# A change to a kernel

A Trainium2 kernel in raw Bass. Each change is traced through the code before it is run; then its result is given, and at the end why.

## The inputs

From the reference program:

~~~python
kernel_name = 'mk_flamingo_gated_d1_seqx_r2_90e205'
~~~

The reference program's inputs, by name, type and shape:

~~~text
x: float32 [4, 1024, 512]
ctx_1024: float32 [4, 1024, 512]
mask_Bx1xSxS2_ik1: int32 [4, 1, 1024, 1024]
g_xattn: float32 [1]
g_ffn: float32 [1]
L0_xattn_adj: float32 [1024, 1024]
L0_xattn_Wq: float32 [512, 512]
L0_xattn_bq: float32 [512]
L0_xattn_Wk: float32 [512, 512]
L0_xattn_bk: float32 [512]
L0_xattn_Wv: float32 [512, 512]
L0_xattn_bv: float32 [512]
L0_xattn_Wo: float32 [512, 512]
L0_xattn_bo: float32 [512]
L0_ffn_cn_w1: float32 [512, 512]
L0_ffn_cn_b1: float32 [512]
L0_ffn_cn_w2: float32 [512, 256]
L0_ffn_cn_b2: float32 [256]
L0_ffn_cn_w3: float32 [256, 128]
L0_ffn_cn_b3: float32 [128]
L0_ffn_cn_w4: float32 [128, 1]
L0_ffn_cn_b4: float32 [1]
L0_ffn_gc_w1: float32 [512, 256]
L0_ffn_gc_b1: float32 [256]
L0_ffn_gc_w2: float32 [256, 128]
L0_ffn_gc_b2: float32 [128]
L0_ffn_gc_w3: float32 [128, 1]
L0_ffn_gc_b3: float32 [1]
L0_ffn_adaptive_range: float32 [1]
~~~

## The kernel

This version passes the check below. Parts that the changes do not touch are left out, as marked.

~~~python
from contextlib import ExitStack
from dataclasses import dataclass
from typing import Any
import numpy as np
import concourse.bass as bass
from concourse import mybir
P = 128
F32 = mybir.dt.float32
F32R = mybir.dt.float32r
I32 = mybir.dt.int32
ALU = mybir.AluOpType
ACT = mybir.ActivationFunctionType
B, S, E, H = 4, 1024, 512, 16
D = E // H
TOK = B * S
ET = E // P
HPG = P // D
CH = 512
NCH = TOK // CH
TT = CH // P
EPS = 1e-5
BASE_COUPLING = 0.1
INV_SQRT_D = float(np.float32(1.0) / np.sqrt(np.float32(D)))
QB = 256
# ... lines 25 to 28 left out
SB_FIRST, SB_END = 16512, 229344
SB_AM = SB_FIRST + 512
SB_V0 = SB_AM + 32768
SB_K0 = SB_V0 + 4096
SB_Q0 = SB_K0 + 16384
SB_Q1 = SB_Q0 + 4096
# ... lines 35 to 40 stand in the diff
        return
# ... lines 42 to 46 left out
class Placer:
    def __init__(self, nc, offset, end):
        self.nc, self.offset, self.end = nc, offset, end
    def __call__(self, name, shape, dt=F32):
        size = 4 * int(np.prod(shape[1:]))
        at, self.offset = self.offset, self.offset + (size + 31) // 32 * 32
        assert self.offset <= self.end, (name, self.offset, self.end)
        return self.nc.alloc_sbuf_tensor_at(name, shape, dt, offset=at)
@dataclass
class Weighted:
# ... lines 57 to 60 left out
    o_all: Any
    rinv_all: Any
    parts: Any
    o_stored: Any
    rinv_stored: Any
# ... lines 66 to 71 stand in the diff
    sp.wait_ge(w.step, 5 * n)
# ... lines 73 to 75 left out
    at = b * S + half * CH
# ... lines 77 to 93 left out
def store_weighted(sp, w, n):
# ... lines 95 to 98 left out
    for part, tile in enumerate((w.hi, w.lo)):
        sp.dma_start(w.parts[part, g * P:(g + 1) * P, at:at + CH], tile[:]).then_inc(w.stored, 16)
def make_identity(pool, ident, filled, ready):
    pool.memset(ident[:], 0.0).then_inc(filled, 1)
    pool.wait_ge(filled, 1)
    pool.affine_select(out=ident[:], in_=ident[:], compare_op=ALU.not_equal, fill=1.0,
                       base=0, pattern=[[-1, P]], channel_multiplier=1).then_inc(ready, 1)
def three_pass(pe, acc, w_hi, w_lo, r_hi, r_lo, first, last):
# ... lines 107 to 115 stand in the diff
        w_hi = sb("p_w_hi", [P, 3, ET, E], F32R)
        w_lo = sb("p_w_lo", [P, 3, ET, E], F32R)
        x_raw = sb("p_x_raw", [P, TT, E])
        c_raw = sb("p_c_raw", [P, ET, CH])
        c_hi = sb("p_c_hi", [P, ET, CH], F32R)
        c_lo = sb("p_c_lo", [P, ET, CH], F32R)
        xn = sb("p_xn", [P, TT, E])
        xT_hi = sb("p_xT_hi", [P, ET, CH], F32R)
        xT_lo = sb("p_xT_lo", [P, ET, CH], F32R)
        out_hi = sb("p_out_hi", [P, ET, CH], F32R)
        out_lo = sb("p_out_lo", [P, ET, CH], F32R)
        v_out = sb("p_v_out", [P, TT, E])
        bv_rows = sb("p_bv_rows", [P, E])
        bias_q = sb("p_bias_q", [P, ET])
        bias_k = sb("p_bias_k", [P, ET])
        stats = sb("p_stats", [P, TT, 6])
        mv = sb("p_mv", [P, TT, 2])
        var_eps = sb("p_var_eps", [P, TT])
        rstd = sb("p_rstd", [P, TT])
        minus_half = sb("p_minus_half", [P, TT])
        acc = ctx.enter_context(nc.psum_tensor("p_acc", [P, 4, CH], F32))
# ... lines 137 to 142 stand in the diff
        wk_tile_loaded = [sem(f"p_wk_tile_loaded{t}") for t in range(ET)]
# ... lines 144 to 151 left out
        mv_ready = sem("p_mv_ready")
        var_ready = sem("p_var_ready")
# ... lines 154 to 160 left out
        hi_ready = sem("p_hi_ready")
# ... lines 162 to 218 left out
        def _(sp):
            for t in range(ET):
                sp.dma_start(c_raw[:, t, :], ctxT[0, t * P:(t + 1) * P, :]).then_inc(c_tile_loaded[t], 16)
            with nc.allow_non_contiguous_dma(reason="a bias of one element per partition"):
# ... lines 223 to 228 stand in the diff
                        return parts[part, m * P:(m + 1) * P, ds(c * CH, CH)]
                    sp.wait_ge(hi_ready, 2 * ET * c + h0 + m + 1)
                    sp.dma_start(tile(0), out_hi[:, m, :].bitcast(F32)).then_inc(stored[m], 16)
                    sp.wait_ge(acc_read, NACC * c + n0 + m + 1 + 4)
                    sp.dma_start(tile(1), out_lo[:, m, :].bitcast(F32)).then_inc(stored[m], 16)
# ... lines 234 to 278 left out
        def _(act):
# ... lines 280 to 297 left out
            def high_parts(c, n0, bias):
                for m in range(4):
                    wait(act, stored[m], 64 * c + (32 if n0 else 0))
                    act.wait_ge(acc_ready, NACC * c + n0 + m + 1)
                    act.activation(out_hi[:, m, :], acc[:, (n0 + m) % 4, :], ACT.Identity,
                                   bias=bias[:, m:m + 1]).then_inc(hi_ready, 1)
# ... lines 304 to 310 left out
                high_parts(c, 8, bias_q)
# ... lines 312 to 317 stand in the diff
            dve.sem_inc(acc_read, 4)
# ... lines 319 to 359 left out
            def chunk(c, more):
# ... lines 361 to 365 left out
                for m in range(4):
                    dve.wait_ge(acc_ready, NACC * c + 4 + m + 1)
                    dve.tensor_tensor(v_out[:, m, :], acc[:, m, :], bv_rows[:], ALU.add).then_inc(acc_read, 1)
# ... lines 369 to 373 left out
            chunk(0, True)
# ... lines 375 to 381 stand in the diff
    UG = UB * NQB
# ... lines 383 to 394 left out
    with ExitStack() as ctx:
        def sem(name):
            return ctx.enter_context(nc.semaphore(name))
        q_st1 = Placer(nc, SB_Q1, SB_WO)("a_q_st1", [P, HPG, QB], F32R)
        masks = Placer(nc, SB_WO, SB_ST)
        m_raw = masks("a_m_raw", [P, 2, S], I32)
        adj_raw = masks("a_adj_raw", [P, 2, S])
# ... lines 402 to 408 stand in the diff
        neg = sb("a_neg", [P, 2, S])
        prob = sb("a_prob", [P, NPROB, S])
# ... lines 411 to 417 stand in the diff
        rinvT = sb("a_rinvT", [UG, P])
        sc_ps = ctx.enter_context(nc.psum_tensor("a_sc_ps", [P, 2, S], F32))
# ... lines 420 to 423 left out
        v_loaded = [sem(f"a_v_loaded{n}") for n in range(2)]
# ... lines 425 to 431 stand in the diff
        wo_loaded = sem("a_wo_loaded")
# ... lines 433 to 474 left out
        def _(sp):
# ... lines 476 to 483 stand in the diff
                sp.wait_ge(v_stored, 32 * (b + 1))
                sp.dma_start(v_sb[g % 2][:], v_all[b * S:(b + 1) * S, g * P:(g + 1) * P].rearrange("(t p) f -> p t f", p=P)
                             ).then_inc(v_loaded[g % 2], 16)
            def store_o(n):
                b, g, qb = n // BPB, n // NQB % GPB, n % NQB
                sp.wait_ge(o_ready, n + 2)
                sp.dma_start(weighted.o_all[g * P:(g + 1) * P, b * S + qb * QB:b * S + (qb + 1) * QB], o_sb[:, n % 2]).then_inc(o_stored[n % 2], 16)
# ... lines 491 to 507 left out
            def load_wo():
                sp.wait_ge(weighted.stored, 32 * WO_BEHIND)
                sp.dma_start(wo_raw[:], WoT.rearrange("(t p) f -> p t f", p=P)).then_inc(wo_loaded, 16)
            load_x(0)
            for t in range(NG * NQB):
# ... lines 513 to 515 left out
                if qb == 1 and G + 1 < NG:
# ... lines 517 to 522 stand in the diff
                if t + 2 in X_SLOTS:
                    store_x(X_SLOTS.index(t + 2))
                if weighted_at(t + 2) is not None:
                    store_weighted(sp, weighted, weighted_at(t + 2))
# ... lines 527 to 542 left out
        def _(pool):
# ... lines 544 to 559 left out
            def minus_infinity(b, t):
                pool.wait_ge(m_loaded[t % 2], 16 * (KT // 2 * (b - 1) + t // 2 + 1))
                pool.tensor_scalar(m_raw[:, t % 2, :].bitcast(F32), m_raw[:, t % 2, :], 0.0, -BIG,
                                   ALU.is_equal, ALU.mult).then_inc(big_ready, 1)
            def add_adj(b, t):
# ... lines 565 to 568 left out
# ... lines 569 to 577 stand in the diff
                pool.tensor_scalar(wo_t[:], wo_raw[:], SPLITTER, 0.0, ALU.mult, ALU.add).then_inc(wo_step, 1)
# ... lines 579 to 581 left out
                pool.tensor_tensor(wo_hi[:], wo_t[:], wo_d[:], ALU.subtract).then_inc(wo_step, 1)
                pool.wait_ge(wo_step, 3)
                pool.tensor_tensor(wo_lo[:], wo_raw[:], wo_hi[:].bitcast(F32), ALU.subtract).then_inc(wo_step, 1)
            def load_first_attention():
                pool.wait_ge(sc_ready, UG * (NG - 1))
                pool.wait_ge(weighted.stored, 32 * 2 * GPB)
                for part, tile in enumerate((X0_hi, X0_lo)):
                    pool.dma_start(tile[:], weighted.parts[part, :, 0:CH].rearrange("(t p) s -> p t s", p=P)).then_inc(X0_loaded, 16)
            for n in range(1, SLOTS):
                G, qb = n // NQB, n % NQB
                b = G // GPB
                if G < NG:
# ... lines 594 to 600 left out
                    if masks:
# ... lines 602 to 605 left out
                        if qb == NQB - 1:
# ... lines 607 to 612 stand in the diff
                    load_first_attention()
                if weighted_at(n) is not None:
                    split_weighted(pool, weighted, weighted_at(n))
# ... lines 616 to 686 left out
        def _(act):
            def read_transposes(p, r):
# ... lines 689 to 695 left out
# ... lines 696 to 703 stand in the diff
# ... lines 704 to 724 left out
# ... lines 725 to 732 stand in the diff
# ... lines 733 to 751 left out
            def step(p, r):
# ... lines 753 to 759 left out
                dve.tensor_tensor_reduce(out=neg[:, r % 2, :], in0=sc_ps[:, r % 2, :], in1=am[:, 2 * qb + qt, :],
                                         scale=-1.0, scalar=3.4e38, op0=ALU.add, op1=ALU.min,
# ... lines 762 to 768 left out
            for k in range(DVE_LAG, 0, -1):
# ... lines 770 to 777 stand in the diff
    GPB = H // HPG
# ... lines 779 to 785 stand in the diff
            return ctx.enter_context(nc.semaphore(name))
# ... lines 787 to 807 stand in the diff
# ... lines 808 to 811 left out
        def x_before(b):
            return xn if at_start(b) else x_rows
        x1 = [low(f"f_x1_{j}", [P, TT, E]) for j in range(NJ)]
        w2 = low("f_w2", [P, ET, F2])
        xn = [sb(f"f_xn{j}", [P, TT, E]) for j in range(NJ)]
        A = [sb("f_A0", [P, ET, CH]), w1_raw]
        Bt = [sb(f"f_B{j}", [P, ET, CH]) for j in range(NJ)]
        u = [sb(f"f_u{j}", [P, ET, CH]) for j in range(NJ)]
        h2 = [sb(f"f_h2_{j}", [P, 2, CH]) for j in range(NJ)]
        gw1 = h2[0][:].rearrange("p m (t f) -> p (m t) f", f=F2)
        gw2 = h2[1][:, 0, 0:2 * F3].rearrange("p (t f) -> p t f", f=F3)
        coef = sb("f_coef", [P, NJ, CH])
# ... lines 824 to 828 left out
        mv = sb("f_mv", [P, TT, 2])
        var_eps = sb("f_var_eps", [P, TT])
        neg_mean = sb("f_neg_mean", [P, TT])
        rstd = sb("f_rstd", [P, TT])
        shift = sb("f_shift", [P, TT])
        minus_half = sb("f_minus_half", [P, TT])
        sums = sb("f_sums", [P, NJ, ET])
        total = sb("f_total", [P, ET])
        g1 = sb("f_g1", [P, 2])
        g2 = sb("f_g2", [P, 1])
        g_tanh = sb("f_g_tanh", [P, 1])
        base = sb("f_base", [P, 1])
        cols = sb("f_cols", [P, NJ, 2 * TT])
        neg_cols = sb("f_neg_cols", [P, NJ, TT])
# ... lines 843 to 858 stand in the diff
        gw_loaded = sem("f_gw_loaded")
        o_ready = sem("f_o_ready")
        x1_ready = sem("f_x1_ready")
        stats_ready = sem("f_stats_ready")
        mv_ready = sem("f_mv_ready")
        var_ready = sem("f_var_ready")
# ... lines 865 to 881 left out
        g2_ready = sem("f_g2_ready")
        gz3_ready = sem("f_gz3_ready")
        g3_ready = sem("f_g3_ready")
        base_ready = sem("f_base_ready")
# ... lines 886 to 888 left out
        h1_ready = sem("f_h1_ready")
        z2_ready = sem("f_z2_ready")
        h2_ready = sem("f_h2_ready")
        z3_ready = sem("f_z3_ready")
        h3_ready = sem("f_h3_ready")
        z4_ready = sem("f_z4_ready")
        t_ready = sem("f_t_ready")
        coef_step = sem("f_coef_step")
        cols_ps_ready = sem("f_cols_ps_ready")
        cols_ready = sem("f_cols_ready")
# ... lines 899 to 949 left out
        def _(pool):
            def load_attention(b, j):
                wait(pool, product_ready, 4 * ET * (NJ * (b - 1) + j + 1) if b else 0)
                pool.wait_ge(weighted.stored, 32 * 2 * GPB * (b + 1))
                for part, tile in enumerate((X_hi[j], X_lo[j])):
# ... lines 955 to 970 stand in the diff
            def split_pair(b, j, pair):
# ... lines 972 to 974 left out
# ... lines 975 to 983 stand in the diff
                pool.tensor_tensor(shift[:], neg_mean[:], rstd[:], ALU.mult).then_inc(shift_ready, 1)
# ... lines 985 to 999 left out
        def _(pe):
            def project(b, j, s):
                k = NJ * TT * b + TT * j + s
                if j > 0:
                    pe.wait_ge(x1_ready, k - TT + 1)
                for t in range(ET):
                    if s == 0 and t == 0:
                        pe.wait_ge(X_loaded[j], 32 * (b + 1))
                    last = three_pass(pe, acc[:, s, :], X_hi[j][:, t, s * P:(s + 1) * P], X_lo[j][:, t, s * P:(s + 1) * P],
                                      wo_hi[:, t, :], wo_lo[:, t, :], t == 0, t == ET - 1)
                last.then_inc(o_ready, 1)
# ... lines 1011 to 1046 left out
            def global_layer2(b):
                pe.wait_ge(g1_ready, b + 1)
                for t in range(2):
                    last = pe.matmul(z4[:, 1, 2:3], gw2[:, t, :], g1[:, t:t + 1], start=t == 0, stop=t == 1)
# ... lines 1051 to 1057 stand in the diff
                    if j == 0:
# ... lines 1059 to 1061 left out
                for t in tiles:
                    pe.wait_ge(h1_ready, ET * k + t + 1)
# ... lines 1064 to 1067 left out
            def layer3(b, n, j):
                k = turn(b, n, j)
                for t in range(2):
                    pe.wait_ge(h2_ready, 2 * k + t + 1)
                    last = pe.matmul(tr[:, j, :], w3[:, t, :], h2[j][:, t, :], start=t == 0, stop=t == 1)
                last.then_inc(z3_ready, 1)
            def layer4(b, n, j):
                k = turn(b, n, j)
# ... lines 1076 to 1082 stand in the diff
                    last = pe.matmul(tr[:, j, 2 * s:2 * s + 2], alpha[:, j, s * P:(s + 1) * P], ident[:, 0:P:P // 2], start=True, stop=True)
                last.then_inc(cols_ps_ready, 1)
# ... lines 1085 to 1093 stand in the diff
                project(b, 1, 2)
                transpose_x(b, 0, 0)
                transpose_x(b, 0, 1)
                project(b, 1, 3)
# ... lines 1098 to 1104 left out
                first_layer(b, 0, 3)
# ... lines 1106 to 1112 stand in the diff
                global_layer2(b)
# ... lines 1114 to 1116 left out
                for k in range(NJ * CYCLES):
# ... lines 1118 to 1120 left out
                    if k == NJ * CYCLES - 1:
                        columns(b, 0)
# ... lines 1123 to 1125 left out
            batches(pe, batch)
# ... lines 1127 to 1142 stand in the diff
                    last = act.activation(xn[j][:, s, :], x1[j][:, s, :], ACT.Identity, scale=rstd[:, s:s + 1], bias=shift[:, s:s + 1])
                last.then_inc(xn_ready, 1)
            def split_x(b, j, pair):
                for place in (2 * pair, 2 * pair + 1):
                    t = ORDER[place]
                    act.wait_ge(xT_ready, ET * (NJ * b + j) + place + 1)
                    act.activation(X_hi[j][:, t, :], xT_bank(place), ACT.Copy, accum_out=sums[:, j, t:t + 1]).then_inc(xT_hi_ready, 1)
# ... lines 1150 to 1159 left out
            def read_own(b, j, m):
                n = ET * (NJ * b + j) + m
                for bank, target in enumerate((Bt, A)):
                    act.wait_ge(product_ready, 4 * n + bank + 1)
                    act.activation(target[j][:, m, :], acc[:, bank, :], ACT.Copy).then_inc(own_read, 1)
            def first_cycle_h1(b, j, m):
# ... lines 1166 to 1185 stand in the diff
                split_pair(b, 0, 0)
# ... lines 1187 to 1200 left out
                read_own(b, 1, 0)
# ... lines 1202 to 1208 stand in the diff
                read_own(b, 1, 2)
# ... lines 1210 to 1219 stand in the diff
                    between = k > 0 and (k - 1) // NJ < CYCLES - 1
# ... lines 1221 to 1228 left out
                    gate(b, n, j)
# ... lines 1230 to 1232 left out
            batches(act, batch)
# ... lines 1234 to 1247 stand in the diff
                dve.tensor_tensor(w1_lo[:, 0:2], w[:, 0:2], w1_hi[:, 0:2].bitcast(F32), ALU.subtract).then_inc(w1_lo_ready, 1)
                dve.wait_ge(w1_hi_ready, 4)
# ... lines 1250 to 1265 stand in the diff
                    last.then_inc(stats_ready, 1)
            def mean_var(b, j):
                k = NJ * b + j
                dve.wait_ge(stats_ready, k + 1)
# ... lines 1270 to 1275 stand in the diff
                    t = ORDER[place]
                    dve.wait_ge(xT_hi_ready, ET * k + place + 1)
                    if place == 2 * pair:
                        dve.wait_ge(pair_copied, 2 * k + pair + 1)
                    else:
                        dve.tensor_tensor(pair_raw[:, pair, :], pair_raw[:, pair, :], xT_bank(place), ALU.add).then_inc(pair_ready, 1)
                    dve.tensor_tensor(X_lo[j][:, t, :], xT_bank(place), X_hi[j][:, t, :].bitcast(F32), ALU.subtract).then_inc(xT_lo_ready, 1)
            def add_shared(b, j, m):
                n = ET * (NJ * b + j) + m
                for step, (target, op) in enumerate(((Bt, ALU.add), (A, ALU.add), (Bt, ALU.subtract), (A, ALU.add))):
# ... lines 1286 to 1290 left out
                    dve.tensor_tensor(target[j][:, m, :], target[j][:, m, :], acc[:, 2 + step // 2, :], op).then_inc(shared_read, 1)
            def coefficients(b, n, j):
                al, be, c = alpha[:, j, :], beta[:, j, :], coef[:, j, :]
                done = coef_steps(b, n, j) - (1, 4, 5)[n]
                dve.wait_ge(t_ready, turn(b, n, j) + 1)
# ... lines 1296 to 1304 stand in the diff
                    dve.tensor_tensor(be, be, c, ALU.add).then_inc(coef_step, 1)
                    dve.wait_ge(coef_step, done + 2)
                    dve.tensor_scalar(al, cross[:], -1.0, 1.0, ALU.mult, ALU.add).then_inc(coef_step, 1)
                else:
                    dve.tensor_tensor(c, c, al, ALU.mult).then_inc(coef_step, 1)
                    dve.wait_ge(coef_step, done + 3)
# ... lines 1311 to 1313 left out
            def mix(b, n, j):
# ... lines 1315 to 1322 left out
                def add(m):
# ... lines 1324 to 1327 left out
                    dve.tensor_tensor(u[j][:, m, :], u[j][:, m, :], other[j][:, m, :], ALU.add).then_inc(u_ready, 1)
                multiply(0)
                for m in range(1, ET):
                    multiply(m)
                    add(m - 1)
                add(ET - 1)
# ... lines 1334 to 1340 stand in the diff
            def finish(b, j, s):
                k = TT * (NJ * b + j) + s
                dve.scalar_tensor_tensor(u[j][:, s, :], xn[j][:, s, :], cols[:, j, 2 * s:2 * s + 1], x1[j][:, s, :], ALU.mult, ALU.add).then_inc(y_base, 1)
                dve.wait_ge(y_base, k + 1)
                for t in range(ET):
                    source, sign = ((2, 1), (3, -1), (0, -1), (1, 1))[t]
                    beta_s = cols[:, j, 2 * s + 1:2 * s + 2] if sign > 0 else neg_cols[:, j, s:s + 1]
                    last = dve.scalar_tensor_tensor(u[j][:, s, t * P:(t + 1) * P], xn[j][:, s, source * P:(source + 1) * P], beta_s,
                                                    u[j][:, s, t * P:(t + 1) * P], ALU.mult, ALU.add)
                last.then_inc(y_ready, 1)
            def batch(b, first, more):
                def finish_before(s):
                    if not first:
# ... lines 1354 to 1365 stand in the diff
                    prepare_weights()
                residual(b, 1, 0)
                finish_before(3)
# ... lines 1369 to 1380 left out
                dve.tensor_tensor(total[:], sums[:, 0, :], sums[:, 1, :], ALU.add).then_inc(total_ready, 1)
                add_shared(b, 0, 3)
                add_shared(b, 1, 0)
                add_shared(b, 1, 1)
# ... lines 1385 to 1391 stand in the diff
                    if n < CYCLES - 1:
# ... lines 1393 to 1404 left out
def gated_block(nc, x, ctxT, mask, adj, WqT, bq, WkT, bk, WvT, g_xattn, g_ffn, bv, WoT, bo, cn_w1, cn_b1, cn_w2, cn_b2, cn_w3, cn_b3,
# ... lines 1406 to 1408 left out
    q_parts = scratch("q_parts", (2, E, TOK))
    k_parts = scratch("k_parts", (2, E, TOK))
    v_all = scratch("v_all", (TOK, E))
# ... lines 1412 to 1414 left out
    x_bo = scratch("x_bo", (TOK, E))
    def at(offset, name, shape, dt=F32):
        return nc.alloc_sbuf_tensor_at(name, shape, dt, offset=offset)
    ident = at(SB_FIRST, "ident", [P, P])
    am = at(SB_AM, "am", [P, S // P, S])
    v_first = at(SB_V0, "v_first", [P, S // P, P])
    k_first = at(SB_K0, "k_first", [P, HPG, S], F32R)
    q_first = at(SB_Q0, "q_first", [P, HPG, QB], F32R)
    X0_hi, X0_lo = at(SB_K0, "X0_hi", [P, ET, CH], F32R), at(SB_K0 + 8192, "X0_lo", [P, ET, CH], F32R)
    w1_raw = at(SB_Q0, "w1_raw", [P, ET, E])
# ... lines 1425 to 1430 stand in the diff
        stored = [sem(f"qk_stored{m}") for m in range(ET)]
        v_stored = sem("v_stored")
        x_bo_stored = sem("x_bo_stored")
        w1_loaded = sem("w1_loaded")
        X0_loaded = sem("X0_loaded")
# ... lines 1436 to 1446 stand in the diff
    from concourse.bass_utils import run_bass_kernel_spmd
    arrays = dict(
        x=x.reshape(TOK, E), mask=mask_Bx1xSxS2_ik1.reshape(TOK, S), adj=L0_xattn_adj,
        ctxT=ctx_1024.reshape(NCH, CH, E).transpose(0, 2, 1),
        WqT=L0_xattn_Wq.T, WkT=L0_xattn_Wk.T, WvT=L0_xattn_Wv.T, WoT=L0_xattn_Wo.T,
        bq=L0_xattn_bq, bk=L0_xattn_bk, bv=L0_xattn_bv, bo=L0_xattn_bo, g_xattn=g_xattn, g_ffn=g_ffn,
        adaptive_range=L0_ffn_adaptive_range)
# ... lines 1454 to 1461 left out
~~~

## The check

Each version is built for the chip and then run in the instruction-level simulator with its race detector on. The run must end, and the outputs must be finite and agree with the reference within bounds. A version can fail by a data race, a semaphore race, a deadlock, NaN or inf, wrong values, a read of memory that it has not written, or a refusal by the build. The simulator fills memory that was never written with NaN and refuses most reads of bytes that still belong to an earlier tile.

## Change 1, to the kernel above

~~~diff
--- before.py
+++ after.py
@@ -35,6 +35,7 @@
 SB_WO = SB_Q1 + 4096
 SB_ST = SB_WO + 16384
 SB_REST = SB_ST + 8192
+SB_SMALL = SB_END - 1536
 ds = bass.ds
 def wait(eng, sem, value):
     if isinstance(value, int) and value <= 0:
@@ -66,6 +67,23 @@
     loaded: Any
     step: Any
     stored: Any
+@dataclass
+class Small:
+    gate_x: Any
+    gate_f: Any
+    b1: Any
+    b2: Any
+    b3: Any
+    gb1: Any
+    gb2: Any
+    half_b4: Any
+    half_gb3: Any
+    range_3: Any
+    range_7: Any
+    w4_col: Any
+    gw3_col: Any
+    w4: Any
+    gw3: Any
 def load_weighted(sp, w, n):
     G, half = n // 2, n % 2
     b, g = G // (H // HPG), G % (H // HPG)
@@ -107,9 +125,9 @@
     pe.matmul(acc, w_hi, r_hi, start=first, stop=False)
     pe.matmul(acc, w_lo, r_hi, start=False, stop=False)
     return pe.matmul(acc, w_hi, r_lo, start=False, stop=last)
-def project_phase(nc, x, ctxT, WqT, bq, WkT, bk, WvT, bv, adj, mask, q_parts, k_parts, v_all, ident, am, k_first, q_first, v_first, stored, v_stored):
+def project_phase(nc, x, ctxT, WqT, bq, WkT, bk, WvT, bv, adj, mask, q_parts, k_parts, v_all, ident, am, k_first, q_first, v_first, stored, v_stored, small, g_xattn, g_ffn):
     with ExitStack() as ctx:
-        sb = Placer(nc, SB_Q1, SB_END)
+        sb = Placer(nc, SB_Q1, SB_SMALL)
         def sem(name):
             return ctx.enter_context(nc.semaphore(name))
         stage = sb("p_stage", [P, 2, ET, E])
@@ -137,6 +155,7 @@
         x_t = ctx.enter_context(nc.psum_tensor("p_x_t", [P, ET, CH], F32))
         w_loaded = [sem(f"p_w_loaded{n}") for n in range(3)]
         b_loaded = sem("p_b_loaded")
+        gate_loaded = sem("p_gate_loaded")
         x_loaded = sem("p_x_loaded")
         c_loaded = sem("p_c_loaded")
         c_tile_loaded = [sem(f"p_c_tile_loaded{t}") for t in range(ET)]
@@ -223,6 +242,8 @@
                 sp.dma_start(bias_q[:], bq.rearrange("(t p) -> p t", p=P)).then_inc(b_loaded, 16)
                 sp.dma_start(bias_k[:], bk.rearrange("(t p) -> p t", p=P)).then_inc(b_loaded, 16)
                 sp.dma_start(bv_rows[:], bv.partition_broadcast(P)).then_inc(b_loaded, 16)
+                sp.dma_start(small.gate_x[:], g_xattn.partition_broadcast(P)).then_inc(gate_loaded, 16)
+                sp.dma_start(small.gate_f[:], g_ffn.partition_broadcast(P)).then_inc(gate_loaded, 16)
             def store_parts(c, parts, n0, h0):
                 for m in range(ET):
                     def tile(part):
@@ -312,6 +333,9 @@
             chunk(0, True)
             with act.Fori(1, NCH - 1) as c:
                 chunk(c, True)
+            act.wait_ge(gate_loaded, 32)
+            for gate in (small.gate_x, small.gate_f):
+                act.activation(gate[:], gate[:], ACT.Tanh)
             chunk(NCH - 1, False)
         @block.vector
         def _(dve):
@@ -375,7 +399,7 @@
             with dve.Fori(1, NCH - 1) as c:
                 chunk(c, True)
             chunk(NCH - 1, False)
-def attention_phase(nc, x, adj, mask, g_xattn, bo, WoT, cn_w1, q_parts, k_parts, v_all, ident, am, k_first, q_first, v_first, stored, v_stored,
+def attention_phase(nc, x, adj, mask, small, small_arrays, bo, WoT, cn_w1, q_parts, k_parts, v_all, ident, am, k_first, q_first, v_first, stored, v_stored,
                     weighted, x_bo, st_rows, x_bo_stored, wo_hi, wo_lo, w1_raw, w1_loaded, X0_hi, X0_lo, X0_loaded):
     NQB = S // QB
     UB = HPG * QB // P
@@ -402,7 +426,7 @@
         wo_raw = Placer(nc, SB_ST, SB_REST)("a_wo_raw", [P, TT, E])
         temps = Placer(nc, SB_WO, SB_ST)
         wo_d, wo_t = temps("a_wo_d", [P, TT, E]), temps("a_wo_t", [P, TT, E])
-        sb = Placer(nc, SB_REST, SB_END)
+        sb = Placer(nc, SB_REST, SB_SMALL)
         q_st = [q_first, q_st1] + [sb(f"a_q_st{n}", [P, HPG, QB], F32R) for n in range(2, NQB)]
         k_st = [k_first, sb("a_k_st1", [P, HPG, S], F32R)]
         v_sb = [v_first, sb("a_v1", [P, KT, P])]
@@ -411,7 +435,6 @@
         probT = sb("a_probT", [P, 2, HPG, KT, QB])
         o_sb = sb("a_o", [P, 2, QB])
         gated_bo = sb("a_gated_bo", [P, E])
-        gate_x = sb("a_gate_x", [P, 1])
         row_min = sb("a_row_min", [P, 2])
         row_sum = sb("a_row_sum", [P, 2, UG])
         rinv = sb("a_rinv", [P, P])
@@ -425,7 +448,8 @@
         adj_loaded = [sem(f"a_adj_loaded{n}") for n in range(2)]
         m_loaded = [sem(f"a_m_loaded{n}") for n in range(2)]
         bo_loaded = sem("a_bo_loaded")
-        gate_ready = sem("a_gate_ready")
+        small_loaded = sem("a_small_loaded")
+        small_halved = sem("a_small_halved")
         bo_ready = sem("a_bo_ready")
         st_loaded = sem("a_st_loaded")
         bo_added = sem("a_bo_added")
@@ -476,8 +500,16 @@
             for n in range(2):
                 sp.sem_inc(o_stored[n], 16)
             sp.sem_inc(rinv_stored, 16)
-            sp.dma_start(gate_x[:], g_xattn.partition_broadcast(P)).then_inc(bo_loaded, 16)
             sp.dma_start(gated_bo[:], bo.partition_broadcast(P)).then_inc(bo_loaded, 16)
+            def load_small():
+                b1, b2, b3, b4, w4, gb1, gb2, gb3, gw3, adaptive_range = small_arrays
+                with nc.allow_non_contiguous_dma(reason="a bias of one element per partition"):
+                    for tile, array in ((small.b1, b1), (small.b2, b2), (small.b3, b3), (small.gb1, gb1), (small.gb2, gb2)):
+                        sp.dma_start(tile[:], array.rearrange("(t p) -> p t", p=P)).then_inc(small_loaded, 16)
+                    for tile, array in ((small.range_3, adaptive_range), (small.half_b4, b4), (small.half_gb3, gb3)):
+                        sp.dma_start(tile[:], array.partition_broadcast(P)).then_inc(small_loaded, 16)
+                    sp.dma_start(small.w4_col[:], w4).then_inc(small_loaded, 16)
+                    sp.dma_start(small.gw3_col[:], gw3).then_inc(small_loaded, 16)
             def load_v(G):
                 b, g = G // GPB, G % GPB
                 wait(sp, pv_ready, NQB * (G - 1))
@@ -517,6 +549,8 @@
                     load_v(G + 1)
                 if qb == 1 and G:
                     store_rinv(G - 1)
+                if t == 3:
+                    load_small()
                 if G % GPB == GPB - 1 and G + 1 < NG:
                     load_masks(G // GPB + 1, 2 * qb)
                     load_masks(G // GPB + 1, 2 * qb + 1)
@@ -569,9 +603,20 @@
                 pool.tensor_tensor(am[:, t, :], m_raw[:, t % 2, :].bitcast(F32), adj_raw[:, t % 2, :], ALU.add).then_inc(am_built, 1)
             def add_bias(c):
                 if c == 0:
+                    pool.wait_ge(bo_loaded, 16)
+                    pool.tensor_tensor(gated_bo[:], gated_bo[:], small.gate_x[:].to_broadcast([P, E]), ALU.mult).then_inc(bo_ready, 1)
                     pool.wait_ge(bo_ready, 1)
                 pool.wait_ge(st_loaded, 16 * (c + 1))
                 pool.tensor_tensor(st_rows[:], st_rows[:], gated_bo[:].unsqueeze(1).to_broadcast([P, TT, E]), ALU.add).then_inc(bo_added, 1)
+            def prepare_small():
+                pool.wait_ge(small_loaded, 16 * 10)
+                for tile in (small.half_b4, small.half_gb3):
+                    pool.tensor_scalar(tile[:], tile[:], 0.5, 0.0, ALU.mult, ALU.add)
+                pool.tensor_scalar(small.range_7[:], small.range_3[:], 0.7, 0.0, ALU.mult, ALU.add).then_inc(small_halved, 1)
+                pool.wait_ge(small_halved, 1)
+                pool.tensor_scalar(small.range_3[:], small.range_3[:], 0.3, 0.0, ALU.mult, ALU.add)
+                pool.tensor_scalar(small.w4[:], small.w4_col[:].to_broadcast([P, P]), 1.0, 0.0, ALU.mult, ALU.add)
+                pool.tensor_scalar(small.gw3[:], small.gw3_col[:].to_broadcast([P, P]), 1.0, 0.0, ALU.mult, ALU.add)
             def split_wo():
                 pool.wait_ge(wo_loaded, 16)
                 pool.wait_ge(am_built, KT * (B - 1))
@@ -607,6 +652,8 @@
                             pool.sem_inc(am_ready, BPB - NQB)
                 if n in X_SLOTS:
                     add_bias(X_SLOTS.index(n))
+                if n == 7:
+                    prepare_small()
                 if n == WO_SLOT:
                     split_wo()
                 if n == NG * NQB:
@@ -696,8 +743,6 @@
                 act.activation(probT[:, (r // UB) % 2, h, 0:4, qt * P:(qt + 1) * P],
                                tr_ps[:, 0, :].rearrange("p (t q) -> p t q", t=4), ACT.Copy).then_inc(tr_read[0], 1)
             act.sem_inc(o_ready, 1)
-            act.wait_ge(bo_loaded, 32)
-            act.activation(gate_x[:], gate_x[:], ACT.Tanh).then_inc(gate_ready, 1)
             def read_output(blk, par, first):
                 if first:
                     return
@@ -725,8 +770,6 @@
         def _(dve):
             dve.memset(rinv[:], 1.0).then_inc(rinv_filled, 1)
             dve.wait_ge(rinv_filled, 1)
-            dve.wait_ge(gate_ready, 1)
-            dve.tensor_scalar(gated_bo[:], gated_bo[:], gate_x[:], None, ALU.mult).then_inc(bo_ready, 1)
             def read_transposes(p, r):
                 if not exists(p, r):
                     return
@@ -770,8 +813,8 @@
                 read_transposes(NPAIR - 1, PAIR - k)
             inverse_sums(NG, 1, False)
             read_rinv(NG, False)
-def ffn_phase(nc, weighted, x_bo, x_bo_stored, g_xattn, g_ffn, ident, wo_hi, wo_lo, w1_raw, w1_loaded, X0_hi, X0_lo, X0_loaded, cn_w1, cn_b1, cn_w2, cn_b2, cn_w3, cn_b3, cn_w4, cn_b4,
-              gc_w1, gc_b1, gc_w2, gc_b2, gc_w3, gc_b3, adaptive_range, out):
+def ffn_phase(nc, weighted, x_bo, x_bo_stored, small, ident, wo_hi, wo_lo, w1_raw, w1_loaded, X0_hi, X0_lo, X0_loaded,
+              cn_w2, cn_w3, gc_w1, gc_w2, out):
     NJ = S // CH
     F2, F3 = E // 2, E // 4
     CYCLES = 3
@@ -779,7 +822,7 @@
     LATE = 2 * (B * GPB - 2)
     ORDER = (0, 2, 1, 3)
     with ExitStack() as ctx:
-        low, staged, sb = Placer(nc, SB_AM, SB_K0), Placer(nc, SB_ST, SB_REST), Placer(nc, SB_REST, SB_END)
+        low, staged, sb = Placer(nc, SB_AM, SB_K0), Placer(nc, SB_ST, SB_REST), Placer(nc, SB_REST, SB_SMALL)
         def ps(name, shape):
             return ctx.enter_context(nc.psum_tensor(name, shape, F32))
         def sem(name):
@@ -787,21 +830,6 @@
         w1_hi = sb("f_w1_hi", [P, 6, E], F32R)
         w1_lo = sb("f_w1_lo", [P, 6, E], F32R)
         w3 = sb("f_w3", [P, 2, F3])
-        w4_col = sb("f_w4_col", [P, 1])
-        w4 = sb("f_w4", [P, P])
-        gw3_col = sb("f_gw3_col", [P, 1])
-        gw3 = sb("f_gw3", [P, P])
-        b1 = sb("f_b1", [P, ET])
-        b2 = sb("f_b2", [P, 2])
-        b3 = sb("f_b3", [P, 1])
-        half_b4 = sb("f_half_b4", [P, 1])
-        gb1 = sb("f_gb1", [P, 2])
-        gb2 = sb("f_gb2", [P, 1])
-        half_gb3 = sb("f_half_gb3", [P, 1])
-        gate_x = sb("f_gate_x", [P, 1])
-        gate_f = sb("f_gate_f", [P, 1])
-        range_3 = sb("f_range_3", [P, 1])
-        range_7 = sb("f_range_7", [P, 1])
         X_hi = [X0_hi, low("f_X_hi1", [P, ET, CH], F32R)]
         X_lo = [X0_lo, low("f_X_lo1", [P, ET, CH], F32R)]
         x_rows = [staged("f_x_rows0", [P, TT, E]), sb("f_x_rows1", [P, TT, E])]
@@ -843,16 +871,11 @@
         acc = ps("f_acc", [P, 4, CH])
         tr = ps("f_tr", [P, 2, CH])
         z4 = ps("f_z4", [P, NJ, CH])
-        small_loaded = sem("f_small_loaded")
-        gate_x_ready = sem("f_gate_x_ready")
         w_loaded = sem("f_w_loaded")
         X_loaded = [X0_loaded, sem("f_X_loaded1")]
         x_loaded = [sem(f"f_x_loaded{j}") for j in range(NJ)]
         y_stored = [sem(f"f_y_stored{j}") for j in range(NJ)]
         filled = sem("f_filled")
-        gate_f_ready = sem("f_gate_f_ready")
-        scaled = sem("f_scaled")
-        copied = sem("f_copied")
         w1_hi_ready = sem("f_w1_hi_ready")
         w1_lo_ready = sem("f_w1_lo_ready")
         w1_sums_ready = sem("f_w1_sums_ready")
@@ -955,16 +978,6 @@
                     src = weighted.parts[part, :, b * S + j * CH:b * S + (j + 1) * CH].rearrange("(t p) s -> p t s", p=P)
                     pool.dma_start(tile[:], src).then_inc(X_loaded[j], 16)
             load_attention(0, 1)
-            with nc.allow_non_contiguous_dma(reason="a bias of one element per partition"):
-                pool.dma_start(gate_x[:], g_xattn.partition_broadcast(P)).then_inc(small_loaded, 16)
-                for tile, array in ((b1, cn_b1), (b2, cn_b2), (b3, cn_b3), (gb1, gc_b1), (gb2, gc_b2)):
-                    pool.dma_start(tile[:], array.rearrange("(t p) -> p t", p=P)).then_inc(small_loaded, 16)
-                for tile, array in ((gate_f, g_ffn), (range_3, adaptive_range), (half_b4, cn_b4), (half_gb3, gc_b3)):
-                    pool.dma_start(tile[:], array.partition_broadcast(P)).then_inc(small_loaded, 16)
-                pool.dma_start(w4_col[:], cn_w4).then_inc(small_loaded, 16)
-                pool.dma_start(gw3_col[:], gc_w3).then_inc(small_loaded, 16)
-            pool.memset(minus_half[:], -0.5).then_inc(filled, 1)
-            pool.wait_ge(filled, 1)
             pool.wait_ge(w1_loaded, 16)
             pool.tensor_tensor(A[0][:, 0:2, :], A[1][:, 2:4, :], A[1][:, 0:2, :], ALU.subtract).then_inc(w1_sums_ready, 1)
             pool.tensor_tensor(A[0][:, 2:4, :], A[1][:, 0:2, :], A[1][:, 2:4, :], ALU.add).then_inc(w1_sums_ready, 1)
@@ -975,9 +988,6 @@
                 pool.tensor_tensor(pair_lo[:, pair, :], pair_raw[:, pair, :], pair_hi[:, pair, :].bitcast(F32), ALU.subtract).then_inc(pair_lo_ready, 1)
             def inverse_std(b, j):
                 k = NJ * b + j
-                pool.wait_ge(mv_ready, k + 1)
-                pool.tensor_scalar(var_eps[:], mv[:, :, 1], EPS, 1.0, ALU.add, ALU.mult).then_inc(var_ready, 1)
-                pool.tensor_scalar(neg_mean[:], mv[:, :, 0], -1.0, 0.0, ALU.mult, ALU.add).then_inc(var_ready, 1)
                 pool.wait_ge(var_ready, 2 * k + 2)
                 pool.tensor_tensor(rstd[:], var_eps[:], minus_half[:], ALU.pow).then_inc(rstd_ready, 1)
                 pool.wait_ge(rstd_ready, k + 1)
@@ -1051,7 +1061,7 @@
                 last.then_inc(gz2_ready, 1)
             def global_layer3(b):
                 pe.wait_ge(g2_ready, b + 1)
-                pe.matmul(z4[:, 1, 3:4], gw3[:], g2[:], start=True, stop=True).then_inc(gz3_ready, 1)
+                pe.matmul(z4[:, 1, 3:4], small.gw3[:], g2[:], start=True, stop=True).then_inc(gz3_ready, 1)
             def layer2(b, n, j, tiles):
                 k = turn(b, n, j)
                 if n == 0 and 0 in tiles:
@@ -1076,7 +1086,7 @@
                 pe.wait_ge(h3_ready, k + 1)
                 if n == 0:
                     pe.wait_ge(g3_ready, b + 1)
-                pe.matmul(z4[:, j, :], w4[:], h2[j][:, 0, :], start=True, stop=True).then_inc(z4_ready, 1)
+                pe.matmul(z4[:, j, :], small.w4[:], h2[j][:, 0, :], start=True, stop=True).then_inc(z4_ready, 1)
             def columns(b, j):
                 pe.wait_ge(coef_step, coef_steps(b, CYCLES - 1, j))
                 for s in range(TT):
@@ -1085,9 +1095,9 @@
             def batch(b, first, more):
                 project(b, 0, 0)
                 project(b, 0, 1)
+                project(b, 0, 2)
                 if not first:
                     columns(b - 1, 1)
-                project(b, 0, 2)
                 project(b, 0, 3)
                 project(b, 1, 0)
                 project(b, 1, 1)
@@ -1106,7 +1116,6 @@
                 first_layer(b, 1, 0)
                 if first:
                     pe.wait_ge(w_loaded, 32)
-                    pe.wait_ge(copied, 2)
                 global_layer1(b)
                 first_layer(b, 1, 1)
                 first_layer(b, 1, 2)
@@ -1127,16 +1136,12 @@
             columns(B - 1, 1)
         @block.scalar
         def _(act):
-            act.wait_ge(small_loaded, 16 * 12)
-            act.activation(gate_x[:], gate_x[:], ACT.Tanh).then_inc(gate_x_ready, 1)
-            act.activation(gate_f[:], gate_f[:], ACT.Tanh).then_inc(gate_f_ready, 1)
             act.wait_ge(w1_loaded, 16)
             act.activation(w1_hi[:, 0:2], A[1][:, 0:2], ACT.Copy).then_inc(w1_hi_ready, 1)
             act.wait_ge(w1_sums_ready, 2)
             act.activation(w1_hi[:, 2:4], A[0][:, 0:2], ACT.Copy).then_inc(w1_hi_ready, 1)
             act.activation(w1_hi[:, 4], A[0][:, 2], ACT.Copy, scale=-1.0).then_inc(w1_hi_ready, 1)
             act.activation(w1_hi[:, 5], A[0][:, 3], ACT.Copy).then_inc(w1_hi_ready, 1)
-            act.wait_ge(scaled, 3)
             def normalise(b, j):
                 act.wait_ge(shift_ready, NJ * b + j + 1)
                 for s in range(TT):
@@ -1166,20 +1171,20 @@
                 if m == 0:
                     wait(act, y_stored[j], 16 * b)
                 act.wait_ge(shared_read, 4 * (ET * (NJ * b + j) + m) + 4)
-                act.activation(u[j][:, m, :], A[j][:, m, :], ACT.Gelu, bias=b1[:, m:m + 1]).then_inc(h1_ready, 1)
+                act.activation(u[j][:, m, :], A[j][:, m, :], ACT.Gelu, bias=small.b1[:, m:m + 1]).then_inc(h1_ready, 1)
             def h1(b, n, j, m):
                 k = ((CYCLES - 1) * b + n - 1) * NJ + j
                 act.wait_ge(u_ready, ET * k + m + 1)
-                act.activation(u[j][:, m, :], u[j][:, m, :], ACT.Gelu, bias=b1[:, m:m + 1]).then_inc(h1_ready, 1)
+                act.activation(u[j][:, m, :], u[j][:, m, :], ACT.Gelu, bias=small.b1[:, m:m + 1]).then_inc(h1_ready, 1)
             def h2_half(b, n, j, m):
                 act.wait_ge(z2_ready, 2 * turn(b, n, j) + m + 1)
-                act.activation(h2[j][:, m, :], acc[:, 2 * j + m, :], ACT.Gelu, bias=b2[:, m:m + 1]).then_inc(h2_ready, 1)
+                act.activation(h2[j][:, m, :], acc[:, 2 * j + m, :], ACT.Gelu, bias=small.b2[:, m:m + 1]).then_inc(h2_ready, 1)
             def h3_all(b, n, j):
                 act.wait_ge(z3_ready, turn(b, n, j) + 1)
-                act.activation(h2[j][:, 0, :], tr[:, j, :], ACT.Gelu, bias=b3[:]).then_inc(h3_ready, 1)
+                act.activation(h2[j][:, 0, :], tr[:, j, :], ACT.Gelu, bias=small.b3[:]).then_inc(h3_ready, 1)
             def gate(b, n, j):
                 act.wait_ge(z4_ready, turn(b, n, j) + 1)
-                act.activation(coef[:, j, :], z4[:, j, :], ACT.Tanh, scale=0.5, bias=half_b4[:]).then_inc(t_ready, 1)
+                act.activation(coef[:, j, :], z4[:, j, :], ACT.Tanh, scale=0.5, bias=small.half_b4[:]).then_inc(t_ready, 1)
             def batch(b, first, more):
                 normalise(b, 0)
                 split_x(b, 0, 0)
@@ -1202,7 +1207,7 @@
                 first_cycle_h1(b, 0, 3)
                 act.wait_ge(gz1_ready, b + 1)
                 for m in range(2):
-                    last = act.activation(g1[:, m:m + 1], z4[:, 1, m:m + 1], ACT.Gelu, scale=1.0 / S, bias=gb1[:, m:m + 1])
+                    last = act.activation(g1[:, m:m + 1], z4[:, 1, m:m + 1], ACT.Gelu, scale=1.0 / S, bias=small.gb1[:, m:m + 1])
                 last.then_inc(g1_ready, 1)
                 read_own(b, 1, 1)
                 first_cycle_h1(b, 1, 0)
@@ -1210,10 +1215,10 @@
                 first_cycle_h1(b, 1, 1)
                 read_own(b, 1, 3)
                 act.wait_ge(gz2_ready, b + 1)
-                act.activation(g2[:], z4[:, 1, 2:3], ACT.Gelu, bias=gb2[:]).then_inc(g2_ready, 1)
+                act.activation(g2[:], z4[:, 1, 2:3], ACT.Gelu, bias=small.gb2[:]).then_inc(g2_ready, 1)
                 first_cycle_h1(b, 1, 2)
                 act.wait_ge(gz3_ready, b + 1)
-                act.activation(g_tanh[:], z4[:, 1, 3:4], ACT.Tanh, scale=0.5, bias=half_gb3[:]).then_inc(g3_ready, 1)
+                act.activation(g_tanh[:], z4[:, 1, 3:4], ACT.Tanh, scale=0.5, bias=small.half_gb3[:]).then_inc(g3_ready, 1)
                 first_cycle_h1(b, 1, 3)
                 for k in range(NJ * CYCLES):
                     n, j = k // NJ, k % NJ
@@ -1234,14 +1239,6 @@
         @block.vector
         def _(dve):
             def prepare_weights():
-                dve.wait_ge(small_loaded, 16 * 12)
-                dve.tensor_scalar(half_b4[:], half_b4[:], 0.5, None, ALU.mult).then_inc(scaled, 1)
-                dve.tensor_scalar(half_gb3[:], half_gb3[:], 0.5, None, ALU.mult).then_inc(scaled, 1)
-                dve.tensor_scalar(range_7[:], range_3[:], 0.7, None, ALU.mult).then_inc(scaled, 1)
-                dve.wait_ge(scaled, 3)
-                dve.tensor_scalar(range_3[:], range_3[:], 0.3, None, ALU.mult).then_inc(copied, 1)
-                dve.tensor_copy(w4[:], w4_col[:].to_broadcast([P, P])).then_inc(copied, 1)
-                dve.tensor_copy(gw3[:], gw3_col[:].to_broadcast([P, P])).then_inc(copied, 1)
                 dve.wait_ge(w1_loaded, 16)
                 w, w_sums = A[1], A[0]
                 dve.wait_ge(w1_hi_ready, 1)
@@ -1250,16 +1247,12 @@
                 dve.tensor_tensor(w1_lo[:, 2:4], w_sums[:, 0:2], w1_hi[:, 2:4].bitcast(F32), ALU.subtract)
                 dve.scalar_tensor_tensor(w1_lo[:, 4], w_sums[:, 2], -1.0, w1_hi[:, 4].bitcast(F32), ALU.mult, ALU.subtract)
                 dve.tensor_tensor(w1_lo[:, 5], w_sums[:, 3], w1_hi[:, 5].bitcast(F32), ALU.subtract).then_inc(w1_lo_ready, 1)
-                dve.wait_ge(copied, 3)
-                dve.wait_ge(gate_f_ready, 1)
             def residual(b, j, s):
                 k = NJ * TT * b + TT * j + s
-                if k == 0:
-                    dve.wait_ge(gate_x_ready, 1)
                 if s == 0:
                     dve.wait_ge(x_loaded[j], 16 * (b + 1))
                 dve.wait_ge(o_ready, k + 1)
-                dve.scalar_tensor_tensor(x1[j][:, s, :], acc[:, s, :], gate_x[:], x_before(b)[j][:, s, :], ALU.mult, ALU.add).then_inc(x1_ready, 1)
+                dve.scalar_tensor_tensor(x1[j][:, s, :], acc[:, s, :], small.gate_x[:], x_before(b)[j][:, s, :], ALU.mult, ALU.add).then_inc(x1_ready, 1)
                 dve.wait_ge(x1_ready, k + 1)
                 last = dve.bn_stats(stats[:, s, :], x1[j][:, s, :])
                 if s == TT - 1:
@@ -1270,6 +1263,9 @@
                 for s in range(TT):
                     last = dve.bn_aggr(mv[:, s, :], stats[:, s, :])
                 last.then_inc(mv_ready, 1)
+                dve.wait_ge(mv_ready, k + 1)
+                dve.tensor_scalar(var_eps[:], mv[:, :, 1], EPS, None, ALU.add).then_inc(var_ready, 1)
+                dve.tensor_scalar(neg_mean[:], mv[:, :, 0], -1.0, None, ALU.mult).then_inc(var_ready, 1)
             def split_x(b, j, pair):
                 k = NJ * b + j
                 for place in (2 * pair, 2 * pair + 1):
@@ -1296,9 +1292,9 @@
                 if n == 0:
                     if j == 0:
                         dve.wait_ge(base_ready, b + 1)
-                    dve.tensor_scalar(be, c, range_3[:], base[:], ALU.mult, ALU.add).then_inc(coef_step, 1)
+                    dve.tensor_scalar(be, c, small.range_3[:], base[:], ALU.mult, ALU.add).then_inc(coef_step, 1)
                     return
-                dve.tensor_scalar(c, c, range_3[:], base[:], ALU.mult, ALU.add).then_inc(coef_step, 1)
+                dve.tensor_scalar(c, c, small.range_3[:], base[:], ALU.mult, ALU.add).then_inc(coef_step, 1)
                 dve.wait_ge(coef_step, done + 1)
                 dve.tensor_tensor(cross[:], c, be, ALU.mult).then_inc(coef_step, 1)
                 if n == 1:
@@ -1334,7 +1330,7 @@
             def gated_columns(b, j):
                 k = NJ * b + j
                 dve.wait_ge(cols_ps_ready, k + 1)
-                dve.tensor_scalar(cols[:, j, :], tr[:, j, 0:2 * TT], gate_f[:], None, ALU.mult).then_inc(cols_ready, 1)
+                dve.tensor_scalar(cols[:, j, :], tr[:, j, 0:2 * TT], small.gate_f[:], None, ALU.mult).then_inc(cols_ready, 1)
                 dve.wait_ge(cols_ready, 2 * k + 1)
                 dve.tensor_scalar(neg_cols[:, j, :], cols[:, j, 1:2 * TT:2], -1.0, None, ALU.mult).then_inc(cols_ready, 1)
                 dve.wait_ge(cols_ready, 2 * k + 2)
@@ -1354,12 +1350,12 @@
                         finish(b - 1, 1, s)
                 residual(b, 0, 0)
                 residual(b, 0, 1)
+                residual(b, 0, 2)
                 if not first:
                     gated_columns(b - 1, 1)
-                finish_before(0)
-                residual(b, 0, 2)
                 residual(b, 0, 3)
                 mean_var(b, 0)
+                finish_before(0)
                 finish_before(1)
                 finish_before(2)
                 if first:
@@ -1385,7 +1381,7 @@
                 add_shared(b, 1, 2)
                 add_shared(b, 1, 3)
                 dve.wait_ge(g3_ready, b + 1)
-                dve.tensor_scalar(base[:], g_tanh[:], range_7[:], BASE_COUPLING, ALU.mult, ALU.add).then_inc(base_ready, 1)
+                dve.tensor_scalar(base[:], g_tanh[:], small.range_7[:], BASE_COUPLING, ALU.mult, ALU.add).then_inc(base_ready, 1)
                 for k in range(NJ * CYCLES):
                     n, j = k // NJ, k % NJ
                     coefficients(b, n, j)
@@ -1425,6 +1421,9 @@
     wo_hi, wo_lo = at(SB_WO, "wo_hi", [P, ET, E], F32R), at(SB_WO + 8192, "wo_lo", [P, ET, E], F32R)
     st_rows = at(SB_ST, "st_rows", [P, TT, E])
     st = [at(SB_ST + 2048 * n, f"st_{name}", [P, CH]) for n, name in enumerate(("o", "rinv", "hi", "lo"))]
+    place = Placer(nc, SB_SMALL, SB_END)
+    columns = dict(gate_x=1, gate_f=1, b1=ET, b2=2, b3=1, gb1=2, gb2=1, half_b4=1, half_gb3=1, range_3=1, range_7=1, w4_col=1, gw3_col=1, w4=P, gw3=P)
+    small = Small(**{name: place(f"small_{name}", [P, width]) for name, width in columns.items()})
     with ExitStack() as ctx:
         def sem(name):
             return ctx.enter_context(nc.semaphore(name))
@@ -1436,11 +1435,11 @@
         weighted = Weighted(*st, o_all, rinv_all, att_parts, [sem(f"o_stored{n}") for n in range(2)], sem("rinv_stored"),
                             sem("weighted_loaded"), sem("weighted_step"), sem("weighted_stored"))
         project_phase(nc, x, ctxT, WqT, bq, WkT, bk, WvT, bv, adj, mask, q_parts, k_parts, v_all, ident, am, k_first, q_first, v_first,
-                      stored, v_stored)
-        attention_phase(nc, x, adj, mask, g_xattn, bo, WoT, cn_w1, q_parts, k_parts, v_all, ident, am, k_first, q_first, v_first,
+                      stored, v_stored, small, g_xattn, g_ffn)
+        attention_phase(nc, x, adj, mask, small, (cn_b1, cn_b2, cn_b3, cn_b4, cn_w4, gc_b1, gc_b2, gc_b3, gc_w3, adaptive_range), bo, WoT, cn_w1, q_parts, k_parts, v_all, ident, am, k_first, q_first, v_first,
                         stored, v_stored, weighted, x_bo, st_rows, x_bo_stored, wo_hi, wo_lo, w1_raw, w1_loaded, X0_hi, X0_lo, X0_loaded)
-        ffn_phase(nc, weighted, x_bo, x_bo_stored, g_xattn, g_ffn, ident, wo_hi, wo_lo, w1_raw, w1_loaded, X0_hi, X0_lo, X0_loaded,
-                  cn_w1, cn_b1, cn_w2, cn_b2, cn_w3, cn_b3, cn_w4, cn_b4, gc_w1, gc_b1, gc_w2, gc_b2, gc_w3, gc_b3, adaptive_range, out)
+        ffn_phase(nc, weighted, x_bo, x_bo_stored, small, ident, wo_hi, wo_lo, w1_raw, w1_loaded, X0_hi, X0_lo, X0_loaded,
+                  cn_w2, cn_w3, gc_w1, gc_w2, out)
 def kernel(x, ctx_1024, mask_Bx1xSxS2_ik1, g_xattn, g_ffn, L0_xattn_adj, L0_xattn_Wq, L0_xattn_bq, L0_xattn_Wk, L0_xattn_bk,
            L0_xattn_Wv, L0_xattn_bv, L0_xattn_Wo, L0_xattn_bo, L0_ffn_adaptive_range, **ffn):
     import concourse.bacc as bacc
~~~

### Trace

1. The diff in order, without judgement.
 - `SB_SMALL = SB_END - 1536`, and a `Small` dataclass of 15 tiles.
 - Project: ends at `SB_SMALL`; two gate DMAs on `gate_loaded`; ACT takes Tanh of both gates before the last chunk.
 - Attention: ends at `SB_SMALL`; `a_gate_x` and `gate_ready` go; `load_small` (SP, t == 3), `prepare_small` (pool, n == 7), and `gated_bo` is scaled on pool.
 - FFN: 15 tiles and six semaphores go; the pool's small DMAs, `minus_half` memset and `filled` wait go; `var_eps` and `neg_mean` move from pool to DVE; the ACT and DVE preparations go; names become `small.*`.
 - PE and DVE: `project(b,0,2)` and `residual(b,0,2)` move ahead of the columns; `finish_before(0)` moves later.
 - Top level: `small` is placed and the call arguments change.

2. Does `small` fit? Thirteen tiles have at most 4 columns, so each is padded to 32 bytes: 416. `w4` and `gw3` are 512 each: 1024. The total of 1440 is within 1536.

3. Does project still fit? It spans 74368 to 227808, which is 153440 bytes. Stage 16384, `w_hi`/`w_lo` 49152, `x_raw` 8192, the c tiles 24576, `xn` 8192, xT 16384, out 16384, `v_out` 8192, `bv_rows` 2048 and small tiles 288 sum to 149792. It fits with 3648 to spare.

4. Does attention fit? 103040 to 227808 is 124768 bytes. Two q stages 8192, k 16384, v 4096, `neg` 8192, `probT` 65536, `o_sb` 2048, `gated_bo` 2048, and 32 + 256 + 512 + 512 give 107808. Each `prob` slot adds 4096. The old limit of 126304 with a 32-byte `gate_x` allowed at most 4 slots; 4 slots make 124192, so 576 bytes remain. For FFN some tile lines are left out; its tiles lose 1440 while the limit falls 1536, so only a fill within 96 bytes of the old limit would overflow. No such total can be formed.

5. Are the gates written before they are read? Two DMAs give `gate_loaded` 32 and ACT waits for 32, so each in-place Tanh reads landed data. The next readers are in later phases: pool `add_bias`, DVE `residual` and DVE `gated_columns`. The lines that separate the phases are left out; nothing printed shows them to be absent.

6. Does `prepare_small` count correctly? `load_small` issues 5 + 3 + 2 = 10 DMAs, which is 160, and the wait is `16 * 10`. The full total leaves no ambiguity of the partial-count kind the Trainium skill describes for DMA semaphores. `range_7` reads `range_3` first, then `small_halved` reaches 1, then `range_3` is overwritten. All operands are SBUF, which GpSimd may access. SP issues at t == 3, ahead of pool slot 7. This place closes.

7. Is `gated_bo` ordered on pool? `bo_loaded` now has one DMA, and the wait is 16. The multiply increments `bo_ready` and pool waits for 1 before the add. The Tanh result came from the project phase. Closed.

8. Does moving `project(b,0,2)` ahead of `columns(b-1,1)` let PE overwrite acc bank 2 while ACT reads it? Bank 2 is last read by `h2_half` of the last turn with j = 1. PE ran `layer3` for that turn earlier, and it waits for `h2_ready` at `2 * k + t + 1` for both halves. That read is over. On DVE, `residual(b,0,2)` waits for `o_ready` k+1, issued before `columns` on PE, so the two orders agree and no cycle appears.

9. DVE now writes `var_eps` and `neg_mean` for k+1. Can pool still be reading those of k? For b = 0: `mean_var(0,0)` gives `var_ready` 2, and pool computes rstd and shift. `mean_var(0,1)` needs `residual(0,1,3)`, hence `project(0,1,3)`, which PE issues after `transpose_x(0,0,0)` and `(0,0,1)`. Those transposes take the normalised rows, which ACT produces only after `shift_ready`; their wait line itself is left out. On that chain pool's reads are over. The counts agree: two increments per k and a wait of `2 * k + 2`. `EPS, None, ALU.add` is an ordinary DVE form.

10. Which waits went with the removed blocks? `scaled`, `copied`, `gate_x_ready`, `gate_f_ready` and `small_loaded` lose producers and printed consumers together, PE's `copied` wait included. `filled` keeps its declaration; both printed uses are gone.

11. The removed pool block also held `pool.memset(minus_half[:], -0.5).then_inc(filled, 1)`. Does anything still read the tile? Yes: `pool.tensor_tensor(rstd[:], var_eps[:], minus_half[:], ALU.pow)` stands as context, and `minus_half = sb("f_minus_half", [P, TT])` is still declared. Does another line write it? No added line does. The moved arithmetic on DVE writes `var_eps` and `neg_mean` only. The `Small` tuple does not contain it. Project's `minus_half` is another tensor, `p_minus_half`, and its bytes lie below 227232, a range that attention's tiles cover again if `prob` has 4 slots.

12. Could an unseen line fill it? The unchanged kernel already had the removed memset with its own wait, so a second fill would have been redundant; nothing printed suggests one.

13. The first trip: k = 0, `var_ready` reaches 2, and pool reads 4 columns of `f_minus_half` that this phase never wrote. The address lies in the FFN region above `SB_REST`, whose bytes were attention's tiles or never touched. The read meets either another tensor's bytes or the NaN fill. It happens on every schedule, before any normalised row exists.

14. The space sums, counts, reordering and gate moves close. The certain fault is the exponent tile with no writer, read at the first `inverse_std`. The forecast is a read of memory holding no data of its own; NaN or wrong values would be the later consequences of the same read.

Verdict before the run: it reads memory that it has not written, or goes out of bounds (chance of passing: 4 in 100).

### Result

The version failed with a data race.

~~~text
RaceCondition: Single-core race (core 0)
WRITE(a_probT_1250) without proper synchronization with prior op READ(p_out_hi_89) that updates qk_stored0 to 496, but this WRITE only waited on qk_stored0 >= 480. The prior op is SDMA packets on HWDGE queue of SP (qSPDynamicHW) engines 0,1,2,3,4,5,6,7,8,9,10,11,12,13,14,15 (#137 on engine 0).
Prior Instruction I-343 :  SP DMACopy wait:S[p_hi_ready]>=R[SP_tmp_340] out=[dt.float32@q_parts_set:R[SP_tmp_271][[4096, 128], [1, 512]], R64[SP_bcreg1_lo:SP_bcreg1_hi]] in=[dt.float32@p_out_hi_89_set:[[2048, 128], [1, 512]], R64[SP_bcreg1_lo:SP_bcreg1_hi]] queue=qSPDynamicHW mode=Copy oob_is_err=True cce_op=AluOpType.bypass single_packet=False ant_dge_precooked=True  update:S[qk_stored0]+=16
Current Instruction I-12483 : ACT Activation wait:S[a_tr_ready0]>=11 out=[dt.float32@a_probT_1250_set+10240:[[16384, 128], [256, 4], [1, 128]]] in=[dt.float32@a_tr_ps_set:[[1024, 128], [1, 512]], 0, 1, 0] func=ActivationFunctionType.Copy  update:S[a_tr_read0]++1
~~~

## Trying a fix

The message pairs an SP store of `out_hi` tile 0 from the last chunk with an ACT copy into `probT`. 496 is 64*7+48, the first `q_parts` store of chunk 7; ACT knows only 480, its 64*7+32 wait in `high_parts`. `a_probT` starts at 156288 (with four `prob` slots, likely) and element 10240 lies at 197248, where `p_out_hi` starts. The change removed `act.wait_ge(bo_loaded, 32)`. The bias DMA is issued behind those stores on the same SP rings, so its arrival proved their reads over. DVE lost the same proof with `gate_ready`, and its transposes likely write `probT` too. Both engines need it again; waiting on `bo_loaded` at 16 supplies it, `v_out` included. Steps 11 to 13 found another omission, the `minus_half` fill, mended too.

~~~diff
--- before.py
+++ after.py
@@ -744,4 +744,5 @@
                                tr_ps[:, 0, :].rearrange("p (t q) -> p t q", t=4), ACT.Copy).then_inc(tr_read[0], 1)
             act.sem_inc(o_ready, 1)
+            act.wait_ge(bo_loaded, 16)
             def read_output(blk, par, first):
                 if first:
@@ -771,4 +772,5 @@
             dve.memset(rinv[:], 1.0).then_inc(rinv_filled, 1)
             dve.wait_ge(rinv_filled, 1)
+            dve.wait_ge(bo_loaded, 16)
             def read_transposes(p, r):
                 if not exists(p, r):
@@ -979,4 +981,6 @@
                     pool.dma_start(tile[:], src).then_inc(X_loaded[j], 16)
             load_attention(0, 1)
+            pool.memset(minus_half[:], -0.5).then_inc(filled, 1)
+            pool.wait_ge(filled, 1)
             pool.wait_ge(w1_loaded, 16)
             pool.tensor_tensor(A[0][:, 0:2, :], A[1][:, 2:4, :], A[1][:, 0:2, :], ALU.subtract).then_inc(w1_sums_ready, 1)
~~~

The one bias DMA spans 128 partitions, hence all sixteen engines, and brings `bo_loaded` to exactly 16, so both waits end and cover the earlier reads on every ring. The restored fill gives `pow` its exponent before first use. No space is added. The remaining risk is in the FFN phase: its tiles moved down by 1440 bytes and may meet attention reads still in flight, and other waits that went with the small loads may have covered hidden lines. Chance of passing: 66 in 100.

The patched version passed the check.

The run confirms that the three hunks together pass; none was tested alone, so the DVE wait and the fill are unproven separately, and no chip ran it. The patch cures the named pair and gives up only ACT's and DVE's freedom to start attention before the bias lands. That `a_probT` starts at 156288 and that DVE writes it rest on left-out lines. "its tiles moved down by 1440 bytes" is too wide: `w3 = sb("f_w3", [P, 2, F3])` and the tiles before it kept their places.

## Why change 1 failed

Within one ring, that is one queue of one DMA engine, a later packet's write comes after an earlier packet's read; this follows from how the check orders DMA packets. Before the change, ACT's own wait on the bias DMAs protected the `out_hi` reads, and `gate_ready` passed that order on to DVE. Pool's `bo_loaded` wait does not order this write of ACT.

A tile must be written before it is read, in the same phase or an earlier one. For `f_minus_half` the removed fill was the only printed writer.

A chip could be harmed: a late store would send probabilities to `q_parts`. How often is not run.

The trace in hindsight. Step 7 checked the `gated_bo` scaling only on Pool, and step 10 listed lost waits only for the FFN. No step asked what else the removed attention lines `act.wait_ge(bo_loaded, 32)` and `dve.wait_ge(gate_ready, 1)` had ordered. Step 5 let unprinted lines stand as a possible separation between phases. Step 4's sizes already put `probT` over `p_out_hi`, given four `prob` slots, and the printed `stored` wait stops at 480 while eight chunks end at 512; comparing them would have raised the question.

Step 14 then declared the gate moves closed, which is false: moving the Tanh out of attention is what took ACT's `bo_loaded` wait away. Steps 13 and 14 took the missing fill as the fault that the run would meet; the run stopped earlier, in attention. The fault of steps 11 to 13 is real in the printed code: change 1 leaves `minus_half` without a printed writer. The patched version restores `pool.memset(minus_half[:], -0.5)` and its wait, so it does not have it. How that fault alone would be reported is not run. The byte sums in steps 2 to 4 recount correctly. Step 1 miscounts the FFN semaphores: five declarations go, since `filled` stays.

To carry over. When a change removes a wait on a DMA, check which earlier DMAs' reads on the same rings the wait also covered, and whether that engine, or one ordered through it, later writes bytes that those DMAs read.
